# A change to a kernel

A Trainium2 kernel in raw Bass. Each change is traced through the code before it is run; then its result is given, and at the end why.

## The inputs

From the reference program:

~~~python
kernel_name = 'mk_adaln_d1_jaxref_r4_d2d41f'
~~~

The reference program's inputs, by name, type and shape:

~~~text
L0_attn_X: float32 [4, 512, 512]
L0_attn_W_in: float32 [512, 1536]
L0_attn_b_in: float32 [1536]
L0_attn_W_out: float32 [512, 512]
L0_attn_b_out: float32 [512]
L0_attn_gamma: float32 [512]
L0_attn_beta: float32 [512]
L0_ffn_W_up: float32 [512, 512]
L0_ffn_W_down: float32 [512, 512]
L0_ffn_W_gate: float32 [8, 512]
L0_ffn_W_expert: float32 [512, 512]
L0_c: float32 [4, 512]
L0_wmod: float32 [512, 3072]
~~~

## The kernel

This version passes the check below. Parts that the changes do not touch are left out, as marked.

~~~python
import concourse.bass as bass
from concourse import mybir
from contextlib import ExitStack
P = 128
B, S, D = 4, 512, 512
NT = S // P
NC = D // P
ROT = D // 4
NE = 8
NCOMP = 6
EPS = 1e-5
MIN_GATE = 0.25
IDENTITY_WEIGHT = 0.5
COL_GAMMA, COL_BETA, COL_BQ, COL_C, COL_WG = 0, NC, 2 * NC, 3 * NC, 3 * NC + NC * B
COLS = COL_WG + NC * NE
WK, WV, WQ, WO = range(4)
WUP, WEXP, WDOWN = WK, WV, WQ
KV_BANKS = ((0, 1), (2, 3))
Q_BANKS = (4, 5, 0, 1)
O_BANKS = (2, 3, 4, 5)
U_BANKS = (4, 5)
E_BANKS = (0, 1, 2, 3)
D_BANKS = (4, 5)
T_BANKS = (6, 7)
SMALL_BANK = 7
def build(nc, X, cols, ident, rot, w, wmod, brow, out):
    f32 = mybir.dt.float32
    f32r = mybir.dt.float32r
    ALU = mybir.AluOpType
    ACT = mybir.ActivationFunctionType
# ... lines 31 to 34 left out
    ROW_CA, ROW_SA, ROW_GA, ROW_GB = range(4)
    mod_rows = nc.dram_tensor("mod_rows", (4, B, D), f32, kind="Internal").ap()
    ctx = ExitStack()
    with ctx:
        def sb(name, shape, dt=f32):
            return ctx.enter_context(nc.sbuf_tensor(name, shape, dt))
        def sem(name):
            return ctx.enter_context(nc.semaphore(name))
        w_hi = sb("w_hi", [P, 4, NC, D], f32r)
        w_lo = sb("w_lo", [P, 4, NC, D], f32r)
# ... lines 45 to 67 left out
        gate_rows = tmp[0:B, 0:2]
        sign = kv[0:B, :, 1, :]
        gate_abs = tmp[0:B, 2:4]
# ... lines 71 to 107 left out
        ps = ctx.enter_context(nc.psum_tensor("ps", [P, 8, 512], f32))
# ... lines 109 to 113 left out
        sa_w = [sem(f"sa_w{k}") for k in range(NC)]
        wkv_in = [[sem(f"wkv_in{k}{i}") for i in range(2)] for k in range(NC)]
        w_in = [sem(f"w_in{i}") for i in range(7)]
        row_out = sem("row_out")
        ca_in = sem("ca_in")
        ga_in = sem("ga_in")
        gb_in = sem("gb_in")
        waits_done = sem("waits_done")
        cst = sem("cst")
        c_exp = sem("c_exp")
        c_steps = sem("c_steps")
        wg_hi_s = sem("wg_hi_s")
        mod_ps = sem("mod_ps")
        mod_sb = sem("mod_sb")
        whi_kv = sem("whi_kv")
        whi = sem("whi")
        wlo = sem("wlo")
        wlo_k, wlo_v = sem("wlo_k"), sem("wlo_v")
        ident_in = sem("ident_in")
        g2_s = sem("g2_s")
        gate_out = sem("gate_out")
        lg_t = sem("lg_t")
        lg_ps2 = sem("lg_ps2")
        bc_ps = sem("bc_ps")
        afold = sem("afold")
        xst_s, xmv_s, xve_s, xrs_s = (sem(n) for n in ("xst_s", "xmv_s", "xve_s", "xrs_s"))
        xnm_s = sem("xnm_s")
# ... lines 141 to 161 left out
        FREE_NSQ, FREE_RNM, FREE_ACC, FREE_O, FREE_DY = 4, 2, 1, NT, 4
        def wait(eng, s, v):
            if not (isinstance(v, int) and v <= 0):
                eng.wait_ge(s, v)
        def tok(b, t):
            return bass.ds((b * NT + t) * D, D)
        def x_slot(b):
            return xs[:, b * NT * D:(b + 1) * NT * D]
        def wait_apart(eng, s, v):
            eng.wait_ge(s, v)
            eng.sem_inc(waits_done, 1)
        N_CONST = 3 * 16
        W_ORDER = (WK, WV, WQ, WO, WUP, WEXP, WDOWN)
        w_raw = (stage[:, 0, :], stage[:, 1, :], x_slot(2), stage[:, 0, :], stage[:, 1, :], stage[:, 0, :], stage[:, 1, :])
        @block.sync
        def _(sp):
# ... lines 178 to 181 left out
            for k in range(NC):
                sp.dma_start(x_slot(3)[:, k * D:(k + 1) * D], wmod[0][:, k * D:(k + 1) * D]).then_inc(sa_w[k], 16)
            sp.dma_start(x_slot(1), wmod[2]).then_inc(wm_in[2], 16)
            sp.dma_start(gate_bc[:], wmod[4]).then_inc(wm_in[4], 16)
            sp.dma_start(idn[:], ident).then_inc(ident_in, 16)
            sp.wait_ge(mod_ps, 1)
            sp.dma_start(x_slot(2), wmod[5]).then_inc(wm_in[5], 16)
            sp.wait_ge(mod_ps, 2)
            sp.dma_start(x_slot(3), wmod[3]).then_inc(wm_in[3], 16)
            for k in range(NC):
                for i in range(2):
                    sp.dma_start(w_raw[i][:, k * D:(k + 1) * D], w[i][:, k * D:(k + 1) * D]).then_inc(wkv_in[k][i], 16)
            sp.wait_ge(mod_sb, 2)
            sp.dma_start(mod_rows[ROW_CA], rows[:, 0, :]).then_inc(row_out, 16)
            sp.dma_start(mod_rows[ROW_SA], rows[:, 1, :]).then_inc(row_out, 16)
            sp.dma_start(bkv_bc[:].rearrange("p a d -> p (a d)"), brow[0:1, 0:2 * D].to_broadcast([P, 2 * D])).then_inc(const_in, 16)
            sp.dma_start(rot_sb[:], rot).then_inc(const_in, 16)
            sp.dma_start(bo_bc[:], brow[0:1, 2 * D:3 * D].to_broadcast([P, D])).then_inc(const_in, 16)
            sp.wait_ge(mod_sb, 6)
            sp.dma_start(mod_rows[ROW_GA], gate_rows[:, 0, :]).then_inc(gate_out, 16)
            sp.dma_start(mod_rows[ROW_GB], gate_rows[:, 1, :]).then_inc(gate_out, 16)
            def load_x(b):
                sp.wait_ge(x_in, b * 16)
                sp.dma_start(x_slot(b).rearrange("p (t d) -> p t d", t=NT), x_batch[b]).then_inc(x_in, 16)
            def load_modulation(b):
                sp.wait_ge(h1_s, b * NT)
                sp.dma_start(ca_bc[:], mod_rows[ROW_CA, bass.ds(b, 1), :].to_broadcast([P, D])).then_inc(ca_in, 16)
                sp.dma_start(sa_bc[:], mod_rows[ROW_SA, bass.ds(b, 1), :].to_broadcast([P, D])).then_inc(ca_in, 16)
            load_x(1)
            sp.wait_ge(gate_out, 32)
            for b in range(B):
                sp.dma_start(gate_bc[:, b * D:(b + 1) * D],
                             mod_rows[ROW_GA, b:b + 1, :].to_broadcast([P, D])).then_inc(ga_in, 16)
            sp.wait_ge(mod_ps, 5)
            sp.dma_start(w_raw[2], w[2]).then_inc(w_in[2], 16)
            sp.wait_ge(wlo_k, NC)
            sp.dma_start(w_raw[3], w[3]).then_inc(w_in[3], 16)
            sp.wait_ge(row_out, 32)
            load_modulation(1)
            sp.wait_ge(wlo, 1)
            load_x(2)
            sp.wait_ge(mod_ps, 6)
            load_x(3)
            sp.wait_ge(wlo_v, NC)
            sp.dma_start(w_raw[4], w[4]).then_inc(w_in[4], 16)
            with sp.Fori(2, B) as b:
                load_modulation(b)
            sp.wait_ge(wlo, 2)
            sp.dma_start(w_raw[5], w[5]).then_inc(w_in[5], 16)
            sp.wait_ge(wlo, 3)
            sp.dma_start(w_raw[6], w[6]).then_inc(w_in[6], 16)
            sp.wait_ge(o_y, B * NT + FREE_O)
            for b in range(B):
                sp.dma_start(gate_bc[:, b * D:(b + 1) * D],
                             mod_rows[ROW_GB, b:b + 1, :].to_broadcast([P, D])).then_inc(gb_in, 16)
            with sp.Fori(0, B * NT) as i:
                sp.wait_ge(out_s, i + 1)
# ... lines 239 to 241 left out
        @block.gpsimd
        def _(pool):
            def power(dst, src, n, s):
                nc.gpsimd.tensor_tensor(dst, src, expo[:, 0:n], ALU.pow).then_inc(s, 1)
            def rstd_x(g):
                pool.wait_ge(xve_s, g + 1)
                power(xrs[:], xve[:], NT, xrs_s)
            def rstd_h(g, t0, n):
                pool.wait_ge(hve_s, g * NT + t0 + n)
                wait(pool, z_s, g * NT)
                nc.gpsimd.tensor_tensor(hrs[:, t0:t0 + n], hve[:, t0:t0 + n], expo[:, 0:n], ALU.pow).then_inc(hrs_s, n)
            def low_k(k):
                pool.wait_ge(whi_kv, 2 * k + 1)
                nc.gpsimd.tensor_tensor(w_lo[:, WK, k, :], w_raw[0][:, k * D:(k + 1) * D],
                                        w_hi[:, WK, k, :].bitcast(f32), ALU.subtract).then_inc(wlo_k, 1)
            def weight(b, t):
                pool.wait_ge(nsq_s, (b * NT + t) * 2 + 2 + FREE_NSQ)
                power(rnm[:, t % 2, :], nsq[:, t % 2, :], 2, rnm_s)
                pool.wait_ge(rnm_s, b * NT + t + 1 + FREE_RNM)
                nc.gpsimd.tensor_tensor(wgt[:, t % 2:t % 2 + 1], rnm[:, t % 2, 0:1], rnm[:, t % 2, 1:2],
                                        ALU.mult).then_inc(wgt_s, 1)
            def residual(g, t):
                base = (g * NT + t) * 3
                h = h1[:, t * D:(t + 1) * D]
                pool.wait_ge(z_s, g * NT + t + 1)
                nc.gpsimd.tensor_tensor(h, h, bo_bc[:], ALU.add).then_inc(r_s, 1)
                wait_apart(pool, r_s, base + 1)
                nc.gpsimd.tensor_tensor(h, h, gate_bc[:, bass.ds(g * D, D)], ALU.mult).then_inc(r_s, 1)
                wait_apart(pool, r_s, base + 2)
                nc.gpsimd.tensor_tensor(xs[:, tok(g, t)], xs[:, tok(g, t)], h, ALU.add).then_inc(r_s, 1)
            def attention_out(b, t):
                wait_apart(pool, o_y, b * NT + t + 1 + FREE_O)
                if t == 0:
                    wait_apart(pool, r_s, (b * NT + NT) * 3)
                nc.gpsimd.tensor_tensor(xs[:, tok(b, t)], xs[:, tok(b, t)], tmp[:, t, :], ALU.add).then_inc(x2_s, 1)
            def scale_rows(g, t):
                pool.wait_ge(xn_s, g * NT + t + 1)
                pool.wait_ge(r_s, ((g - 1) * NT + t + 1) * 3)
                if t == 0:
                    pool.wait_ge(ca_in, g * 32)
                nc.gpsimd.tensor_tensor(h1[:, t * D:(t + 1) * D], z[:, t, :], ca_bc[:], ALU.mult).then_inc(scaled_s, 1)
            def attention(b, last):
                weight(b, 0)
                residual(b, 1)
                weight(b, 1)
                residual(b, 2)
                rstd_h(b + 1, 0, NT) if last else rstd_x(b + 1)
                weight(b, 2)
                residual(b, 3)
                weight(b, 3)
                if not last:
                    for t in range(NT):
                        scale_rows(b + 1, t)
                    rstd_h(b + 1, 0, 2)
                    rstd_h(b + 1, 2, 2)
                    residual(b + 1, 0)
                for t in range(NT):
                    attention_out(b, t)
            pool.sem_inc(rnm_s, FREE_RNM)
            pool.wait_ge(cst, 4)
            rstd_x(0)
            rstd_h(0, 0, 2)
            rstd_h(0, 2, 2)
            for k in range(NC):
                low_k(k)
            pool.wait_ge(ga_in, B * 16)
            pool.wait_ge(const_in, N_CONST)
            residual(0, 0)
            with pool.Fori(0, B - 1) as b:
                attention(b, False)
            attention(B - 1, True)
            def ffn_out(b, t):
                n = b * NT + t
                wait_apart(pool, d_y, n * 2 + 2 + FREE_DY)
                nc.gpsimd.tensor_tensor(xs[:, tok(b, t)], xs[:, tok(b, t)], tmp[:, t, :], ALU.add).then_inc(out_s, 1)
            with pool.Fori(0, B - 1) as b:
# ... lines 318 to 323 left out
        def _(act):
            def split_hi(i):
                act.wait_ge(w_in[i], 16)
                if i == 4:
                    act.wait_ge(kv_ps, B * NT)
                if i == 6:
                    act.wait_ge(q_ps, B * NC)
                nc.scalar.activation(w_hi[:, W_ORDER[i]].rearrange("p k n -> p (k n)"), w_raw[i], ACT.Copy).then_inc(whi, 1)
            def norm_sums(b, t):
                act.wait_ge(kv_sb, b * NT + t + 1)
                act.wait_ge(rnm_s, b * NT + t - 1 + FREE_RNM)
                for i in range(2):
                    act.wait_ge(nsq_s, (b * NT + t) * 2 + i + FREE_NSQ)
                    nc.scalar.activation(sqj[:], kv[:, t % 2, i, :], ACT.Square,
                                         accum_out=nsq[:, t % 2, i:i + 1]).then_inc(nsq_s, 1)
            def split_hi_kv(k):
                for i in range(2):
                    act.wait_ge(wkv_in[k][i], 16)
                    nc.scalar.activation(w_hi[:, W_ORDER[i], k, :], w_raw[i][:, k * D:(k + 1) * D],
                                         ACT.Copy).then_inc(whi_kv, 1)
            def normalise_x(g, t0, n):
                act.wait_ge(xnm_s, g + 1)
                wait(act, t_ps, g * NC)
                for t in range(t0, t0 + n):
                    nc.scalar.activation(z[:, t, :], xs[:, tok(g, t)], ACT.Identity, bias=xnm[:, t:t + 1],
                                         scale=xrs[:, t:t + 1]).then_inc(xn_s, 1)
            def normalise(g, t0, n):
                act.wait_ge(hnm_s, g * NT + t0 + n)
                if t0 == 0:
                    wait(act, t_ps, g * NC)
                for t in range(t0, t0 + n):
                    src = h1[:, t * D:(t + 1) * D] if first_ln(g) else xs[:, tok(g_off(g), t)]
                    nc.scalar.activation(z[:, t, :], src, ACT.Identity, bias=hnm[:, t:t + 1],
                                         scale=hrs[:, t:t + 1]).then_inc(z_s, 1)
            def t_evac(g, c, ffn, after_q=False):
                n = g * NC + c
                act.wait_ge(t_ps, n + 1)
                if after_q and c < 2:
                    act.wait_ge(q_los, n - 1)
                else:
                    wait(act, t_los, n - 1)
                if ffn:
                    j = bass.ds((g - B) * NC + c, 1)
                    scale, bias = cb_col[:, j], sb_col[:, j]
                else:
                    scale, bias = col[:, COL_GAMMA + c:COL_GAMMA + c + 1], col[:, COL_BETA + c:COL_BETA + c + 1]
                nc.scalar.activation(full[:, c % 2, :], ps[:, T_BANKS[c % 2], :], ACT.Identity,
                                     bias=bias, scale=scale).then_inc(t_full, 1)
                act.wait_ge(t_full, n + 1)
                nc.scalar.activation(t_hi[:, c, :], full[:, c % 2, :], ACT.Copy).then_inc(t_his, 1)
            def q_evac(b, c):
                n = b * NC + c
                act.wait_ge(q_ps, n + 1)
                if c == 0:
                    act.wait_ge(ab_sb, b + 1)
                if c >= 2:
                    act.wait_ge(q_los, n - 1)
                else:
                    act.wait_ge(t_los, n + 3)
                nc.scalar.activation(full[:, c % 2, :], ps[:, Q_BANKS[c], :], ACT.Identity,
                                     bias=ab_col[:, c:c + 1], scale=a_col[:, c:c + 1]).then_inc(q_full, 1)
                act.wait_ge(q_full, n + 1)
                nc.scalar.activation(g_hi[:, c, :], full[:, c % 2, :], ACT.Copy).then_inc(q_his, 1)
            def u_evac(b, c):
                act.wait_ge(u_ps, b * NC + c + 1)
                nc.scalar.activation(g_hi[:, c, :], ps[:, U_BANKS[c % 2], :], ACT.Relu).then_inc(u_his, 1)
            def e_evac(b, t):
                act.wait_ge(e_ps, b * NT + t + 1)
                if t == 0:
                    act.wait_ge(rsum_s, b + 1)
                act.wait_ge(d_y, (b * NT + t - 2) * 2 + 1 + FREE_DY)
                nc.scalar.activation(es[:, t % 2, :], ps[:, E_BANKS[t], :], ACT.Copy,
                                     scale=rsum[:, t:t + 1]).then_inc(es_s, 1)
            def attention(b, last):
                for t in range(NT):
                    if isinstance(b, int) and b == 0 and t == 1:
                        split_hi(2)
                    norm_sums(b, t)
                    if t >= 2 and not last:
                        normalise_x(b + 1, t * 2 - 4, 2)
                if isinstance(b, int) and b == 0:
                    split_hi(3)
                state["first"] = not last
                if last:
                    split_hi(4)
                    split_hi(5)
                    normalise(b + 1, 0, NT)
                for c in range(NC):
                    q_evac(b, c)
                if not last:
                    normalise(b + 1, 0, 2)
                    normalise(b + 1, 2, 2)
                for c in range(NC):
                    if c == 0:
                        act.wait_ge(q_ps, b * NC + NC)
                    t_evac(b + 1, c, last, after_q=True)
            state = {"first": True}
            def first_ln(g):
                return state["first"]
            def g_off(g):
                return g - B
            act.sem_inc(nsq_s, FREE_NSQ)
            act.wait_ge(col_in, 16)
            nc.scalar.activation(sc_t[:, 0, :], col[:, COL_C:COL_C + NC * B], ACT.Exp, scale=-1.0).then_inc(c_exp, 1)
            nc.scalar.activation(wg_r[:, :, 0:NE], col[:, COL_WG:COLS].rearrange("p (k e) -> p k e", k=NC),
                                 ACT.Copy).then_inc(wg_hi_s, 1)
            normalise_x(0, 0, NT)
            normalise(0, 0, 2)
            normalise(0, 2, 2)
            split_hi_kv(0)
            for c in range(NC):
                t_evac(0, c, False)
                if c < NC - 1:
                    split_hi_kv(c + 1)
                if c == 0:
                    act.wait_ge(mod_ps, 5)
                    nc.scalar.activation(gate_rows, ps[0:B, 4:6, :], ACT.Copy, scale=2.0).then_inc(g2_s, 1)
            act.wait_ge(mod_sb, 7)
            attention(0, False)
            with act.Fori(1, B - 1) as b:
                attention(b, False)
            attention(B - 1, True)
            split_hi(6)
            def ffn(b, last):
                act.wait_ge(lg_ps, b + 1)
                nc.scalar.activation(lgt[:], ps[0:2 * NE, SMALL_BANK, :], ACT.Copy).then_inc(lg_t, 1)
                for c in range(NC):
                    u_evac(b, c)
                    if c == 1:
                        act.wait_ge(top_s, b * 5 + 5)
                        nc.scalar.activation(tex[:], tdif[:], ACT.Exp).then_inc(ex_s, 1)
                if not last:
                    normalise(b + B + 1, 0, NT)
                for c in range(NC):
                    if not last:
# ... lines 459 to 471 left out
        def _(dve):
            v = nc.vector
            def split_lo(i):
                dve.wait_ge(whi, i - 1)
                if i == 4:
                    dve.wait_ge(kv_ps, B * NT)
                r = W_ORDER[i]
                v.tensor_tensor(w_lo[:, r].rearrange("p k n -> p (k n)"), w_raw[i],
                                w_hi[:, r].rearrange("p k n -> p (k n)").bitcast(f32), ALU.subtract).then_inc(wlo, 1)
            def x_stats(g, t0, n):
                if t0 == 0:
                    dve.wait_ge(x_in, g * 16 + 16)
                for t in range(t0, t0 + n):
                    v.bn_stats(xst[:, t, :], xs[:, tok(g, t)]).then_inc(xst_s, 1)
            def x_aggr(g):
                for t in range(NT):
                    wait_apart(dve, xst_s, g * NT + t + 1)
                    v.bn_aggr(xmv[:, t, :], xst[:, t, :]).then_inc(xmv_s, 1)
                dve.wait_ge(xmv_s, g * NT + NT)
                v.tensor_scalar(xve[:], xmv[:, :, 1], EPS, None, ALU.add).then_inc(xve_s, 1)
            def x_shift(g):
                dve.wait_ge(xrs_s, g + 1)
                v.scalar_tensor_tensor(xnm[:], xmv[:, :, 0], -1.0, xrs[:], ALU.mult, ALU.mult).then_inc(xnm_s, 1)
            def h_row(g, t):
                n = g * NT + t
                h = h1[:, t * D:(t + 1) * D]
                if isinstance(g, int) and g == 0:
                    dve.wait_ge(scaled0_s, t + 1)
                    v.tensor_tensor(h, h, ps[:, 3, :], ALU.add).then_inc(h1_s, 1)
                else:
                    dve.wait_ge(scaled_s, n + 1 - NT)
                    v.tensor_tensor(h, h, sa_bc[:], ALU.add).then_inc(h1_s, 1)
            def h_stats(g, t):
                dve.wait_ge(h1_s, g * NT + t + 1)
                v.bn_stats(hst[:, t, :], h1[:, t * D:(t + 1) * D]).then_inc(hst_s, 1)
            def x2_rows(g, t):
                if t == 0:
                    wait_apart(dve, x2_s, (g - B + 1) * NT)
                v.bn_stats(hst[:, t, :], xs[:, tok(g - B, t)]).then_inc(hst_s, 1)
            def h_aggr(g, t0, n):
                for t in range(t0, t0 + n):
                    wait_apart(dve, hst_s, g * NT + t + 1)
                    v.bn_aggr(hmv[:, t, :], hst[:, t, :]).then_inc(hmv_s, 1)
                dve.wait_ge(hmv_s, g * NT + t0 + n)
                v.tensor_scalar(hve[:, t0:t0 + n], hmv[:, t0:t0 + n, 1], EPS, None, ALU.add).then_inc(hve_s, n)
            def h_shift(g, t0, n):
                dve.wait_ge(hrs_s, g * NT + t0 + n)
                v.scalar_tensor_tensor(hnm[:, t0:t0 + n], hmv[:, t0:t0 + n, 0], -1.0, hrs[:, t0:t0 + n],
                                       ALU.mult, ALU.mult).then_inc(hnm_s, n)
            def t_split(g, c):
                dve.wait_ge(t_his, g * NC + c + 1)
                v.tensor_tensor(t_lo[:, c, :], full[:, c % 2, :], t_hi[:, c, :].bitcast(f32),
                                ALU.subtract).then_inc(t_los, 1)
            def kv_rows(b, t):
                n = b * NT + t
                pair = KV_BANKS[t % 2]
                dve.wait_ge(kv_ps, n + 1)
                dve.wait_ge(nsq_s, (n - 1) * 2 + FREE_NSQ)
                v.tensor_tensor(kv[:, t % 2], ps[:, pair[0]:pair[0] + 2, :], bkv_bc[:], ALU.add).then_inc(kv_sb, 1)
            def kv_products(b, t):
                n = b * NT + t
                k, val = kv[:, t % 2, 0, :], kv[:, t % 2, 1, :]
                dve.wait_ge(kv_sb, n + 1)
                v.tensor_tensor(cross[:, 0:ROT], k[:, 0:ROT], val[:, ROT:2 * ROT], ALU.mult).then_inc(kcross, 1)
                v.tensor_tensor(cross[:, ROT:2 * ROT], k[:, ROT:2 * ROT], val[:, 0:ROT], ALU.mult).then_inc(kcross, 1)
                dve.wait_ge(kacc, n + FREE_ACC)
                v.tensor_tensor(prod[:, 0:D], k, val, ALU.mult).then_inc(kprod, 1)
                dve.wait_ge(kcross, n * 2 + 2)
                v.tensor_tensor(prod[:, D + ROT:D + 2 * ROT], cross[:, 0:ROT], cross[:, ROT:2 * ROT],
                                ALU.add).then_inc(krot, 1)
                dve.wait_ge(kprod, n + 1)
                v.tensor_tensor(prod[:, D:D + ROT], prod[:, 0:ROT], prod[:, ROT:2 * ROT], ALU.subtract).then_inc(krot, 1)
                dve.wait_ge(krot, n * 3 + 2)
                v.tensor_tensor(prod[:, D:D + 2 * ROT], prod[:, D:D + 2 * ROT], rot_sb[:, t, :],
                                ALU.mult).then_inc(krot, 1)
            def kv_sum(b, t):
                n = b * NT + t
                dve.wait_ge(krot, n * 3 + 3)
                dve.wait_ge(wgt_s, n + 1)
                if t == 0:
                    v.tensor_scalar(acc[:], prod[:], wgt[:, 0:1], None, ALU.mult).then_inc(kacc, 1)
                else:
                    dve.wait_ge(kacc, n + FREE_ACC)
                    v.scalar_tensor_tensor(acc[:], prod[:], wgt[:, t % 2:t % 2 + 1], acc[:],
                                           ALU.mult, ALU.add).then_inc(kacc, 1)
            def a_pairs(b):
                dve.wait_ge(kacc, b * NT + NT + FREE_ACC)
                blocks = acc[:].rearrange("p (g i r) -> p g i r", g=3, i=2)
                v.tensor_tensor(fold[:], blocks[:, 0:3:2, 0, :], blocks[:, 0:3:2, 1, :], ALU.add).then_inc(afold, 1)
                dve.wait_ge(afold, b * 3 + 1)
                v.tensor_tensor(pair[:, 0, :], fold[:, 0, :], fold[:, 1, :], ALU.add).then_inc(afold, 1)
                v.tensor_tensor(pair[:, 1, :], fold[:, 0, :], fold[:, 1, :], ALU.subtract).then_inc(afold, 1)
            def a_evac(b):
                dve.wait_ge(a_ps, b + 1)
                v.tensor_scalar(a_col[:], ps[:, SMALL_BANK, 0:NC], 1.0 - IDENTITY_WEIGHT, IDENTITY_WEIGHT,
                                ALU.mult, ALU.add).then_inc(a_sb, 1)
                dve.wait_ge(a_sb, b + 1)
                v.tensor_tensor(ab_col[:], a_col[:], col[:, COL_BQ:COL_BQ + NC], ALU.mult).then_inc(ab_sb, 1)
            def q_split(b, c):
                dve.wait_ge(q_his, b * NC + c + 1)
                v.tensor_tensor(g_lo[:, c, :], full[:, c % 2, :], g_hi[:, c, :].bitcast(f32),
                                ALU.subtract).then_inc(q_los, 1)
            def o_evac(b, t):
                n = b * NT + t
                dve.wait_ge(o_ps, n + 1)
                v.tensor_tensor(tmp[:, t, :], ps[:, O_BANKS[t], :], gate_bc[:, bass.ds(b * D, D)],
                                ALU.mult).then_inc(o_y, 1)
            def attention(b, last):
                for t in range(NT):
                    kv_rows(b, t)
                    if t > 0:
                        kv_sum(b, t - 1)
                    kv_products(b, t)
                    if t < 2 and not last:
                        x_stats(b + 1, 2 * t, 2)
                        if t == 1:
                            x_aggr(b + 1)
                    elif t == 0:
                        for j in range(NT):
                            x2_rows(B, j)
                        h_aggr(B, 0, NT)
                    elif t == 2 and not last:
                        x_shift(b + 1)
                    elif t == 1:
                        h_shift(B, 0, NT)
                    if isinstance(b, int) and b == 0 and t == 1:
                        split_lo(2)
                kv_sum(b, NT - 1)
                a_pairs(b)
                if isinstance(b, int) and b == 0:
                    split_lo(3)
                if last:
                    a_evac(b)
                    q_split(b, 0)
                    q_split(b, 1)
                    split_lo(4)
                    q_split(b, 2)
                    q_split(b, 3)
                    split_lo(5)
                else:
                    dve.wait_ge(ca_in, b * 32 + 32)
                    h_row(b + 1, 0)
                    h_row(b + 1, 1)
                    a_evac(b)
                    h_stats(b + 1, 0)
                    h_stats(b + 1, 1)
                    q_split(b, 0)
                    h_aggr(b + 1, 0, 2)
                    h_row(b + 1, 2)
                    q_split(b, 1)
                    h_shift(b + 1, 0, 2)
                    h_row(b + 1, 3)
                    h_stats(b + 1, 2)
                    q_split(b, 2)
                    h_stats(b + 1, 3)
                    h_aggr(b + 1, 2, 2)
                    q_split(b, 3)
                    h_shift(b + 1, 2, 2)
                for c in range(NC):
                    t_split(b + 1, c)
                for t in range(NT):
                    o_evac(b, t)
            def guard_gates(done):
                v.tensor_scalar(sign, gate_rows, 0.0, 0.5, ALU.is_ge, ALU.subtract).then_inc(mod_sb, 1)
                v.scalar_tensor_tensor(gate_abs, gate_rows, -1.0, gate_rows, ALU.mult, ALU.max).then_inc(mod_sb, 1)
                dve.wait_ge(mod_sb, done + 2)
                v.scalar_tensor_tensor(gate_rows, gate_abs, 2 * MIN_GATE, sign, ALU.max, ALU.mult).then_inc(mod_sb, 1)
            for s, n in ((kacc, FREE_ACC), (o_y, FREE_O), (d_y, FREE_DY)):
                dve.sem_inc(s, n)
            v.memset(half[:, 0:1], 1.0).then_inc(cst, 1)
            v.memset(half[:, 1:2], 0.5).then_inc(cst, 1)
            v.memset(ones[:], 1.0).then_inc(cst, 1)
            v.memset(expo[:], -0.5).then_inc(cst, 1)
            dve.wait_ge(c_exp, 1)
            v.tensor_scalar(sc_t[:, 1, :], sc_t[:, 0, :], 1.0, None, ALU.add).then_inc(c_steps, 1)
            dve.wait_ge(c_steps, 1)
            v.reciprocal(sc_t[:, 2, :], sc_t[:, 1, :]).then_inc(c_steps, 1)
            dve.wait_ge(c_steps, 2)
            v.tensor_tensor(sc[:], sc_t[:, 2, :], col[:, COL_C:COL_C + NC * B], ALU.mult).then_inc(c_steps, 1)
            dve.wait_ge(wg_hi_s, 1)
            v.tensor_tensor(wg_r[:, :, NE:2 * NE], col[:, COL_WG:COLS].rearrange("p (k e) -> p k e", k=NC),
                            wg_r[:, :, 0:NE].bitcast(f32), ALU.subtract).then_inc(c_steps, 1)
            x_stats(0, 0, NT)
            x_aggr(0)
            dve.wait_ge(mod_ps, 1)
            v.tensor_scalar(rows[:, 0, :], ps[0:B, 0, :], 1.0, None, ALU.add).then_inc(mod_sb, 1)
            x_shift(0)
            dve.wait_ge(mod_ps, 2)
            v.tensor_copy(rows[:, 1, :], ps[0:B, 1, :]).then_inc(mod_sb, 1)
            def scale_row0(t):
                dve.wait_ge(bc_ps, 1)
                dve.wait_ge(xn_s, t + 1)
                v.tensor_tensor(h1[:, t * D:(t + 1) * D], z[:, t, :], ps[:, 2, :], ALU.mult).then_inc(scaled0_s, 1)
            scale_row0(0)
            scale_row0(1)
# ... lines 667 to 670 left out
            h_stats(0, 1)
            h_aggr(0, 0, 2)
            scale_row0(2)
            scale_row0(3)
            h_shift(0, 0, 2)
            h_row(0, 2)
            h_row(0, 3)
            h_stats(0, 2)
            h_stats(0, 3)
            h_aggr(0, 2, 2)
            dve.wait_ge(mod_ps, 4)
            v.tensor_scalar(cb_col[:].rearrange("p (b c) -> p c b", c=NC),
                            ps[:, 0, 0:NC * B].rearrange("p (c b) -> p c b", c=NC), 1.0, None, ALU.add).then_inc(mod_sb, 1)
            h_shift(0, 2, 2)
            for c in range(NC):
                if c == 1:
                    dve.wait_ge(g2_s, 1)
                    guard_gates(3)
                dve.wait_ge(whi_kv, 2 * c + 2)
                v.tensor_tensor(w_lo[:, WV, c, :], w_raw[1][:, c * D:(c + 1) * D],
                                w_hi[:, WV, c, :].bitcast(f32), ALU.subtract).then_inc(wlo_v, 1)
                t_split(0, c)
            dve.wait_ge(mod_ps, 6)
            v.tensor_copy(sb_col[:].rearrange("p (b c) -> p c b", c=NC),
                          ps[:, 1, 0:NC * B].rearrange("p (c b) -> p c b", c=NC)).then_inc(mod_sb, 1)
            dve.wait_ge(const_in, N_CONST)
            dve.wait_ge(row_out, 32)
            attention(0, False)
            with dve.Fori(1, B - 1) as b:
                attention(b, False)
            attention(B - 1, True)
            split_lo(6)
            def routing(b):
                dve.wait_ge(lg_ps2, b + 1)
                v.tensor_copy(lg2[:], ps[:, SMALL_BANK, 0:NT * 2 * NE].rearrange("p (t e) -> p t e", t=NT)).then_inc(lg_s, 1)
                dve.wait_ge(lg_s, b * 2 + 1)
                v.tensor_tensor(lg[:], lg2[:, :, 0:NE], lg2[:, :, NE:2 * NE], ALU.add).then_inc(lg_s, 1)
                wait_apart(dve, lg_s, b * 2 + 2)
                for t in range(NT):
                    v.max(top8[:, t, :], lg[:, t, :]).then_inc(top_s, 1)
                dve.wait_ge(top_s, b * 5 + 4)
                v.tensor_tensor(tdif[:], top8[:, :, 0:2], top8[:, :, 0:1].to_broadcast([P, NT, 2]),
                                ALU.subtract).then_inc(top_s, 1)
            def routing_sum(b):
                dve.wait_ge(ex_s, b + 1)
                v.tensor_tensor(tsum[:], tex[:, :, 0], tex[:, :, 1], ALU.add).then_inc(lg_sum, 1)
                dve.wait_ge(lg_sum, b * 3 + 1)
                v.reciprocal(trec[:], tsum[:]).then_inc(lg_sum, 1)
                dve.wait_ge(lg_sum, b * 3 + 2)
                v.tensor_tensor(trw[:], tex[:], trec[:].rearrange("p (t o) -> p t o", o=1).to_broadcast([P, NT, 2]),
                                ALU.mult).then_inc(lg_sum, 1)
                dve.wait_ge(lg_sum, b * 3 + 3)
                v.tensor_tensor(rsum[:], trw[:, :, 0], trw[:, :, 1], ALU.add).then_inc(rsum_s, 1)
            def u_split(b, c):
                dve.wait_ge(u_his, b * NC + c + 1)
                v.scalar_tensor_tensor(g_lo[:, c, :], ps[:, U_BANKS[c % 2], :], 0.0, g_hi[:, c, :].bitcast(f32),
                                       ALU.max, ALU.subtract).then_inc(u_los, 1)
            def d_evac(b, t, last):
                n = b * NT + t
                y = tmp[:, t, :]
                dve.wait_ge(d_ps, n + 1)
                dve.wait_ge(es_s, n + 1)
                if last:
                    dve.wait_ge(out_s, n - 3)
                v.tensor_tensor(y, ps[:, D_BANKS[t % 2], :], es[:, t % 2, :], ALU.add).then_inc(d_y, 1)
                dve.wait_ge(d_y, n * 2 + 1 + FREE_DY)
                v.tensor_tensor(y, y, gate_bc[:, bass.ds(b * D, D)], ALU.mult).then_inc(d_y, 1)
            def ffn(b, last):
                for c in range(NC):
# ... lines 740 to 762 left out
        def _(pe):
            mm = nc.tensor.matmul
            def three(dst, l_hi, l_lo, r_hi, r_lo, start, stop):
                mm(dst, l_hi, r_hi, start=start, stop=False)
                mm(dst, l_hi, r_lo, start=False, stop=False)
                return mm(dst, l_lo, r_hi, start=False, stop=stop)
            def mod_row(bank, src, sems):
                for k in range(NC):
                    pe.wait_ge(sems[k % len(sems)], 16)
                    last = mm(ps[0:B, bank, :], sc[:, k * B:(k + 1) * B], src[:, k * D:(k + 1) * D],
                              start=(k == 0), stop=(k == NC - 1))
                last.then_inc(mod_ps, 1)
            def mod_col(bank, src, s):
                pe.wait_ge(s, 16)
                for c in range(NC):
                    for k in range(NC):
                        last = mm(ps[:, bank, c * B:(c + 1) * B], src[:, k * D + c * P:k * D + (c + 1) * P],
                                  sc[:, k * B:(k + 1) * B], start=(k == 0), stop=(k == NC - 1))
                last.then_inc(mod_ps, 1)
            def transposes(g, c):
                if c == 0:
                    pe.wait_ge(z_s, g * NT + NT)
                wait(pe, t_full, g * NC + c - 1)
                for t in range(NT):
                    last = nc.tensor.transpose(ps[:, T_BANKS[c % 2], t * P:(t + 1) * P], z[:, t, c * P:(c + 1) * P], idn[:])
                last.then_inc(t_ps, 1)
# ... lines 789 to 803 left out
            def feature_chunk(bank, r, c, s):
                for k in range(NC):
                    last = three(ps[:, bank, :], w_hi[:, r, k, c * P:(c + 1) * P], w_lo[:, r, k, c * P:(c + 1) * P],
                                 t_hi[:, k, :], t_lo[:, k, :], k == 0, k == NC - 1)
                last.then_inc(s, 1)
            def a_sums(b):
                pe.wait_ge(afold, b * 3 + 3)
                a = ps[:, SMALL_BANK, :]
                mm(a[:, 0:1], pair[:, 0, :], half[:, 1:2], start=True, stop=True)
                mm(a[:, 1:2], pair[:, 1, :], half[:, 1:2], start=True, stop=True)
                mm(a[:, 2:3], acc[:, 2 * P:3 * P], half[:, 0:1], start=True, stop=True)
                mm(a[:, 3:4], acc[:, 3 * P:4 * P], half[:, 0:1], start=True, stop=True).then_inc(a_ps, 1)
            def attention(b, last):
                for t in range(NT):
                    kv_tile(b, t)
                for c in range(NC):
                    if c == 2:
                        pe.wait_ge(kv_sb, b * NT + 3)
                    if c == 3:
                        a_sums(b)
                    if c == 0:
                        pe.wait_ge(wlo, 1)
                        pe.wait_ge(t_los, b * NC + NC)
                        pe.wait_ge(o_y, b * NT + FREE_O)
                    feature_chunk(Q_BANKS[c], WQ, c, q_ps)
                for c in range(NC):
                    pe.wait_ge(q_los, b * NC + c + 1)
                    for t in range(NT):
                        if c == 0 and t == 0:
                            pe.wait_ge(kv_sb, b * NT + NT)
                            pe.wait_ge(wlo, 2)
                        if c == 0 and t == 3:
                            pe.wait_ge(q_los, b * NC + 2)
                        done = three(ps[:, O_BANKS[t], :], g_hi[:, c, t * P:(t + 1) * P], g_lo[:, c, t * P:(t + 1) * P],
                                     w_hi[:, WO, c, :], w_lo[:, WO, c, :], c == 0, c == NC - 1)
                        if c == NC - 1:
                            done.then_inc(o_ps, 1)
                    if last:
                        if c == 0:
                            transposes(b + 1, 0)
                        if c < NC - 1:
                            transposes(b + 1, c + 1)
                    elif c == 2:
                        transposes(b + 1, 0)
                        transposes(b + 1, 1)
                    elif c == 3:
                        transposes(b + 1, 2)
                        transposes(b + 1, 3)
# ... lines 852 to 854 left out
            for i in range(2):
                pe.wait_ge(mod_sb, i + 1)
                mm(ps[:, 2 + i, :], ones[:], rows[0:1, i, :], start=True, stop=True).then_inc(bc_ps, 1)
            mod_row(4, x_slot(1), wm_in[2:3])
            mod_col(0, gate_bc[:], wm_in[4])
            mod_row(5, x_slot(2), wm_in[5:6])
            pe.wait_ge(ident_in, 16)
            transposes(0, 0)
            transposes(0, 1)
            mod_col(1, x_slot(3), wm_in[3])
            transposes(0, 2)
            transposes(0, 3)
            pe.wait_ge(mod_sb, 7)
            with pe.Fori(0, B - 1) as b:
                attention(b, False)
            attention(B - 1, True)
            def ffn(b, last):
                pe.wait_ge(t_los, (b + B) * NC + NC)
                for k in range(NC):
                    mm(ps[0:2 * NE, SMALL_BANK, :], wg_r[:, k, :], t_hi[:, k, :], start=(k == 0), stop=False)
                    done = mm(ps[0:NE, SMALL_BANK, :], wg_r[:, k, 0:NE], t_lo[:, k, :], start=False, stop=(k == NC - 1))
                done.then_inc(lg_ps, 1)
                pe.wait_ge(wlo, 3)
                for c in range(NC):
                    if c < 2:
                        pe.wait_ge(o_y, B * NT - 1 + c + FREE_O)
                        pe.wait_ge(d_y, (b * NT + c - 2) * 2 + 1 + FREE_DY)
                    else:
                        pe.wait_ge(u_los, b * NC + c - 1)
                    feature_chunk(U_BANKS[c % 2], WUP, c, u_ps)
                    if c == 0:
                        wait_apart(pe, lg_t, b + 1)
                        for t in range(NT):
                            done = nc.tensor.transpose(ps[:, SMALL_BANK, t * 2 * NE:(t + 1) * 2 * NE],
                                                       lgt[:, t * P:(t + 1) * P], idn[0:2 * NE, 0:2 * NE])
                        done.then_inc(lg_ps2, 1)
                pe.wait_ge(wlo, 4)
                for t in range(NT):
                    for k in range(NC):
                        done = three(ps[:, E_BANKS[t], :], t_hi[:, k, t * P:(t + 1) * P], t_lo[:, k, t * P:(t + 1) * P],
                                     w_hi[:, WEXP, k, :], w_lo[:, WEXP, k, :], k == 0, k == NC - 1)
                    done.then_inc(e_ps, 1)
                if not last:
                    pe.wait_ge(lg_s, b * 2 + 1)
                    transposes(b + B + 1, 0)
                    transposes(b + B + 1, 1)
                for t in range(NT):
# ... lines 902 to 906 left out
                    for k in range(NC):
                        done = three(ps[:, D_BANKS[t % 2], :], g_hi[:, k, t * P:(t + 1) * P], g_lo[:, k, t * P:(t + 1) * P],
                                     w_hi[:, WDOWN, k, :], w_lo[:, WDOWN, k, :], k == 0, k == NC - 1)
                    done.then_inc(d_ps, 1)
                    if t == 0 and not last:
                        transposes(b + B + 1, 2)
# ... lines 913 to 921 left out
    def chunks(m):
        return np.ascontiguousarray(m.reshape(NC, P, -1).transpose(1, 0, 2).reshape(P, -1))
    w_in = a["L0_attn_W_in"].reshape(D, 3, D)[:, :, perm]
# ... lines 925 to 943 left out
def kernel(**inputs):
    import numpy as np
    import concourse.bacc as bacc
    from concourse.bass_utils import run_bass_kernel_spmd
    arrays = layout(inputs)
    nc = bacc.Bacc("TRN2", target_bir_lowering=False, num_devices=1, dynamic_dma_scratch_size=1024)
    args = {k: nc.dram_tensor(f"in_{k}", v.shape, mybir.dt.from_np(v.dtype), kind="ExternalInput").ap()
            for k, v in arrays.items()}
    out = nc.dram_tensor("out_0", (B, S, D), mybir.dt.float32, kind="ExternalOutput").ap()
    build(nc, **args, out=out)
    r = run_bass_kernel_spmd(nc, [{f"in_{k}": v for k, v in arrays.items()}], core_ids=[0])
    return r.results[0]["out_0"]
~~~

## The check

Each version is built for the chip and then run in the instruction-level simulator with its race detector on. The run must end, and the outputs must be finite and agree with the reference within bounds. A version can fail by a data race, a semaphore race, a deadlock, NaN or inf, wrong values, a read of memory that it has not written, or a refusal by the build. The simulator fills memory that was never written with NaN and refuses most reads of bytes that still belong to an earlier tile.

## Change 1, to the kernel above

~~~diff
--- before.py
+++ after.py
@@ -125,7 +125,7 @@
         wg_hi_s = sem("wg_hi_s")
         mod_ps = sem("mod_ps")
         mod_sb = sem("mod_sb")
-        whi_kv = sem("whi_kv")
+        whi_k, whi_v = sem("whi_k"), sem("whi_v")
         whi = sem("whi")
         wlo = sem("wlo")
         wlo_k, wlo_v = sem("wlo_k"), sem("wlo_v")
@@ -191,15 +191,17 @@
             for k in range(NC):
                 for i in range(2):
                     sp.dma_start(w_raw[i][:, k * D:(k + 1) * D], w[i][:, k * D:(k + 1) * D]).then_inc(wkv_in[k][i], 16)
+            sp.wait_ge(mod_ps, 5)
+            sp.dma_start(w_raw[2], w[2]).then_inc(w_in[2], 16)
             sp.wait_ge(mod_sb, 2)
             sp.dma_start(mod_rows[ROW_CA], rows[:, 0, :]).then_inc(row_out, 16)
             sp.dma_start(mod_rows[ROW_SA], rows[:, 1, :]).then_inc(row_out, 16)
+            sp.wait_ge(mod_sb, 5)
+            sp.dma_start(mod_rows[ROW_GA], gate_rows[:, 0, :]).then_inc(gate_out, 16)
+            sp.dma_start(mod_rows[ROW_GB], gate_rows[:, 1, :]).then_inc(gate_out, 16)
             sp.dma_start(bkv_bc[:].rearrange("p a d -> p (a d)"), brow[0:1, 0:2 * D].to_broadcast([P, 2 * D])).then_inc(const_in, 16)
             sp.dma_start(rot_sb[:], rot).then_inc(const_in, 16)
             sp.dma_start(bo_bc[:], brow[0:1, 2 * D:3 * D].to_broadcast([P, D])).then_inc(const_in, 16)
-            sp.wait_ge(mod_sb, 6)
-            sp.dma_start(mod_rows[ROW_GA], gate_rows[:, 0, :]).then_inc(gate_out, 16)
-            sp.dma_start(mod_rows[ROW_GB], gate_rows[:, 1, :]).then_inc(gate_out, 16)
             def load_x(b):
                 sp.wait_ge(x_in, b * 16)
                 sp.dma_start(x_slot(b).rearrange("p (t d) -> p t d", t=NT), x_batch[b]).then_inc(x_in, 16)
@@ -207,13 +209,11 @@
                 sp.wait_ge(h1_s, b * NT)
                 sp.dma_start(ca_bc[:], mod_rows[ROW_CA, bass.ds(b, 1), :].to_broadcast([P, D])).then_inc(ca_in, 16)
                 sp.dma_start(sa_bc[:], mod_rows[ROW_SA, bass.ds(b, 1), :].to_broadcast([P, D])).then_inc(ca_in, 16)
-            load_x(1)
             sp.wait_ge(gate_out, 32)
             for b in range(B):
                 sp.dma_start(gate_bc[:, b * D:(b + 1) * D],
                              mod_rows[ROW_GA, b:b + 1, :].to_broadcast([P, D])).then_inc(ga_in, 16)
-            sp.wait_ge(mod_ps, 5)
-            sp.dma_start(w_raw[2], w[2]).then_inc(w_in[2], 16)
+            load_x(1)
             sp.wait_ge(wlo_k, NC)
             sp.dma_start(w_raw[3], w[3]).then_inc(w_in[3], 16)
             sp.wait_ge(row_out, 32)
@@ -251,7 +251,7 @@
                 wait(pool, z_s, g * NT)
                 nc.gpsimd.tensor_tensor(hrs[:, t0:t0 + n], hve[:, t0:t0 + n], expo[:, 0:n], ALU.pow).then_inc(hrs_s, n)
             def low_k(k):
-                pool.wait_ge(whi_kv, 2 * k + 1)
+                pool.wait_ge(whi_k, k + 1)
                 nc.gpsimd.tensor_tensor(w_lo[:, WK, k, :], w_raw[0][:, k * D:(k + 1) * D],
                                         w_hi[:, WK, k, :].bitcast(f32), ALU.subtract).then_inc(wlo_k, 1)
             def weight(b, t):
@@ -336,11 +336,9 @@
                     act.wait_ge(nsq_s, (b * NT + t) * 2 + i + FREE_NSQ)
                     nc.scalar.activation(sqj[:], kv[:, t % 2, i, :], ACT.Square,
                                          accum_out=nsq[:, t % 2, i:i + 1]).then_inc(nsq_s, 1)
-            def split_hi_kv(k):
-                for i in range(2):
-                    act.wait_ge(wkv_in[k][i], 16)
-                    nc.scalar.activation(w_hi[:, W_ORDER[i], k, :], w_raw[i][:, k * D:(k + 1) * D],
-                                         ACT.Copy).then_inc(whi_kv, 1)
+            def split_hi_k(k):
+                act.wait_ge(wkv_in[k][0], 16)
+                nc.scalar.activation(w_hi[:, WK, k, :], w_raw[0][:, k * D:(k + 1) * D], ACT.Copy).then_inc(whi_k, 1)
             def normalise_x(g, t0, n):
                 act.wait_ge(xnm_s, g + 1)
                 wait(act, t_ps, g * NC)
@@ -395,19 +393,19 @@
                 nc.scalar.activation(es[:, t % 2, :], ps[:, E_BANKS[t], :], ACT.Copy,
                                      scale=rsum[:, t:t + 1]).then_inc(es_s, 1)
             def attention(b, last):
-                for t in range(NT):
-                    if isinstance(b, int) and b == 0 and t == 1:
-                        split_hi(2)
+                state["first"] = not last
+                for t in range(NT):
+                    if isinstance(b, int) and b == 0 and t == 2:
+                        split_hi(3)
                     norm_sums(b, t)
-                    if t >= 2 and not last:
-                        normalise_x(b + 1, t * 2 - 4, 2)
-                if isinstance(b, int) and b == 0:
-                    split_hi(3)
-                state["first"] = not last
+                    if t >= 2:
+                        if last:
+                            normalise(b + 1, t * 2 - 4, 2)
+                        else:
+                            normalise_x(b + 1, t * 2 - 4, 2)
                 if last:
                     split_hi(4)
                     split_hi(5)
-                    normalise(b + 1, 0, NT)
                 for c in range(NC):
                     q_evac(b, c)
                 if not last:
@@ -430,15 +428,13 @@
             normalise_x(0, 0, NT)
             normalise(0, 0, 2)
             normalise(0, 2, 2)
-            split_hi_kv(0)
+            act.wait_ge(mod_ps, 5)
+            nc.scalar.activation(gate_abs, ps[0:B, 4:6, :], ACT.Abs, scale=2.0).then_inc(g2_s, 1)
             for c in range(NC):
+                split_hi_k(c)
                 t_evac(0, c, False)
-                if c < NC - 1:
-                    split_hi_kv(c + 1)
-                if c == 0:
-                    act.wait_ge(mod_ps, 5)
-                    nc.scalar.activation(gate_rows, ps[0:B, 4:6, :], ACT.Copy, scale=2.0).then_inc(g2_s, 1)
-            act.wait_ge(mod_sb, 7)
+            split_hi(2)
+            act.wait_ge(mod_sb, 6)
             attention(0, False)
             with act.Fori(1, B - 1) as b:
                 attention(b, False)
@@ -586,20 +582,19 @@
                         x_stats(b + 1, 2 * t, 2)
                         if t == 1:
                             x_aggr(b + 1)
-                    elif t == 0:
-                        for j in range(NT):
-                            x2_rows(B, j)
-                        h_aggr(B, 0, NT)
-                    elif t == 2 and not last:
+                    elif t < 2:
+                        x2_rows(B, 2 * t)
+                        x2_rows(B, 2 * t + 1)
+                        if t == 1:
+                            h_aggr(B, 0, NT)
+                    elif t == 2 and last:
+                        h_shift(B, 0, NT)
+                    elif t == 2:
                         x_shift(b + 1)
-                    elif t == 1:
-                        h_shift(B, 0, NT)
-                    if isinstance(b, int) and b == 0 and t == 1:
-                        split_lo(2)
+                    if isinstance(b, int) and b == 0 and t == 2:
+                        split_lo(3)
                 kv_sum(b, NT - 1)
                 a_pairs(b)
-                if isinstance(b, int) and b == 0:
-                    split_lo(3)
                 if last:
                     a_evac(b)
                     q_split(b, 0)
@@ -631,11 +626,6 @@
                     t_split(b + 1, c)
                 for t in range(NT):
                     o_evac(b, t)
-            def guard_gates(done):
-                v.tensor_scalar(sign, gate_rows, 0.0, 0.5, ALU.is_ge, ALU.subtract).then_inc(mod_sb, 1)
-                v.scalar_tensor_tensor(gate_abs, gate_rows, -1.0, gate_rows, ALU.mult, ALU.max).then_inc(mod_sb, 1)
-                dve.wait_ge(mod_sb, done + 2)
-                v.scalar_tensor_tensor(gate_rows, gate_abs, 2 * MIN_GATE, sign, ALU.max, ALU.mult).then_inc(mod_sb, 1)
             for s, n in ((kacc, FREE_ACC), (o_y, FREE_O), (d_y, FREE_DY)):
                 dve.sem_inc(s, n)
             v.memset(half[:, 0:1], 1.0).then_inc(cst, 1)
@@ -682,17 +672,26 @@
             v.tensor_scalar(cb_col[:].rearrange("p (b c) -> p c b", c=NC),
                             ps[:, 0, 0:NC * B].rearrange("p (c b) -> p c b", c=NC), 1.0, None, ALU.add).then_inc(mod_sb, 1)
             h_shift(0, 2, 2)
-            for c in range(NC):
-                if c == 1:
-                    dve.wait_ge(g2_s, 1)
-                    guard_gates(3)
-                dve.wait_ge(whi_kv, 2 * c + 2)
-                v.tensor_tensor(w_lo[:, WV, c, :], w_raw[1][:, c * D:(c + 1) * D],
-                                w_hi[:, WV, c, :].bitcast(f32), ALU.subtract).then_inc(wlo_v, 1)
-                t_split(0, c)
+            def split_v(k):
+                raw, hi = w_raw[1][:, k * D:(k + 1) * D], w_hi[:, WV, k, :]
+                dve.wait_ge(wkv_in[k][1], 16)
+                v.tensor_copy(hi, raw).then_inc(whi_v, 1)
+                dve.wait_ge(whi_v, k + 1)
+                v.tensor_tensor(w_lo[:, WV, k, :], raw, hi.bitcast(f32), ALU.subtract).then_inc(wlo_v, 1)
+            split_v(0)
+            dve.wait_ge(mod_ps, 5)
+            v.tensor_scalar(sign, ps[0:B, 4:6, :], 0.0, 0.5, ALU.is_ge, ALU.subtract).then_inc(mod_sb, 1)
+            dve.wait_ge(g2_s, 1)
+            dve.wait_ge(mod_sb, 4)
+            v.scalar_tensor_tensor(gate_rows, gate_abs, 2 * MIN_GATE, sign, ALU.max, ALU.mult).then_inc(mod_sb, 1)
+            t_split(0, 0)
             dve.wait_ge(mod_ps, 6)
             v.tensor_copy(sb_col[:].rearrange("p (b c) -> p c b", c=NC),
                           ps[:, 1, 0:NC * B].rearrange("p (c b) -> p c b", c=NC)).then_inc(mod_sb, 1)
+            for c in range(1, NC):
+                split_v(c)
+                t_split(0, c)
+            split_lo(2)
             dve.wait_ge(const_in, N_CONST)
             dve.wait_ge(row_out, 32)
             attention(0, False)
@@ -864,7 +863,7 @@
             mod_col(1, x_slot(3), wm_in[3])
             transposes(0, 2)
             transposes(0, 3)
-            pe.wait_ge(mod_sb, 7)
+            pe.wait_ge(mod_sb, 6)
             with pe.Fori(0, B - 1) as b:
                 attention(b, False)
             attention(B - 1, True)
~~~

### Trace

1. The hunks in order, without judgement.
- `whi_kv` is replaced by `whi_k` and `whi_v`.
- SP: the `w[2]` load (x_slot(2), `w_in[2]`) moves up behind `mod_ps` 5. The gate stores move ahead of the constant loads and wait `mod_sb` 5, not 6. `load_x(1)` moves behind the `ga_in` loads.
- Pool: `low_k` waits `whi_k`, k+1.
- ACT: `split_hi_k` does WK only. In `attention`, `state["first"]` is set first, `split_hi(3)` moves to t == 2, `split_hi(2)` leaves, and the last `normalise` is spread over t = 2, 3.
- ACT prologue: `gate_abs` is written by `ACT.Abs` from PSUM banks 4 and 5, then `split_hi(2)` follows the t_evacs, with `mod_sb` 6.
- DVE `attention`: `x2_rows`, `h_aggr`, `h_shift` and `split_lo(3)` move.
- DVE prologue: `guard_gates` goes, `split_v` comes, `sign` reads PSUM banks 4 and 5, `sb_col` moves up.
- PE: `mod_sb` 6 for 7.

2. Count of `mod_sb`. Increments are rows 0 (1), rows 1 (2), `cb_col` (3), `sign` (4), `gate_rows` (5), `sb_col` (6), all on DVE, whose queue is strict FIFO by the Trainium skill's PSUM page. `dve.wait_ge(mod_sb, 4)` therefore means `sign` is written; SP's 5 means `gate_rows`; PE's and ACT's 6 mean all. The totals agree.

3. SP's earlier wait on `mod_ps` 5: can it block itself? The printed PE lines give bank 4 as 3, `mod_col(0)` as 4, `mod_row(5)` as 5 and `mod_col(1)` as 6. Their loads, `wm_in[2]`, `[4]`, `[5]`, are issued above the wait, and `mod_sb` 1 and 2 come from DVE without further SP work. No cycle. x_slot(2) held wmod[5], read by `mod_row(5, x_slot(2), ...)`, so `mod_ps` 5 also closes the overwrite by `w[2]`.

4. `sp.wait_ge(mod_sb, 5)` needs `split_v(0)` (`wkv_in[0][1]`, already issued) and `g2_s`. ACT's Abs follows `normalise(0, 2, 2)`, whose `hnm_s` comes from `h_shift(0, 2, 2)`, which DVE runs before `split_v(0)`. That chain runs forward.
`gate_bc` was read by `mod_col(0, gate_bc[:], ...)`, count 4, so the `ga_in` loads are safe after 5. x_slot(1) was read at count 3, so `load_x(1)` is safe too.

5. Prologue interleaving. ACT runs `split_hi_k(c)` then `t_evac(0, c)`. `t_evac(0, 2)` waits `t_los` 1 and `t_evac(0, 3)` waits 2. DVE gives `t_split(0, 0)`, then `sb_col` behind `mod_ps` 6, then `split_v(1)`, `t_split(0, 1)`.
Could `mod_ps` 6 need a later `t_split`? PE issues `mod_col(1, ...)` after `transposes(0, 1)`, which waits `t_full` 0, skipped; `transposes(0, 2)` comes afterwards. It does not.
At the end `split_lo(2)` waits `whi` 1 from `split_hi(2)`, which needs `t_los` 2 only and `w_in[2]`.

6. The weights. WK hi is from ACT, `whi_k` k+1, consumed by `low_k`. WV hi is from DVE `tensor_copy(hi, raw)`, FP32 to `f32r`, with `whi_v` k+1 awaited before the subtraction; this covers the same-engine read-after-write that the Trainium skill's VectorE page warns of.
The tile `w_hi` is `f32r`, and DVE already writes `f32r` into `w_lo`. Whether a plain copy rounds as ACT's Copy did is not stated, but an unrounded copy would leave a zero low part and only the multiply's own precision.
SP's reuse of stage 0 waits `wlo_k` 4: ACT's reads come before `whi_k`, Pool's before `wlo_k`. Reuse of stage 1 waits `wlo_v` 4; both readers are DVE. The start of `kv_tile` is left out, so its waits are not seen.

7. Gate arithmetic. Abs gives |2g|. `sign` is (g >= 0) - 0.5. The result max(|2g|, 0.5) * ±0.5 is ±max(|g|, 0.25), the old value. Shapes are [4, 2, 512] throughout, and each instruction has at most one PSUM tensor input. The scalar-engine page lists abs among the functions in every set.
`gate_abs` is written before `g2_s` and read after it. `sign` lies in `kv`, overwritten by `kv_rows(0, 0)` behind `kv_ps`, which PE begins only after `mod_sb` 6.

8. Do the two reads of banks 4 and 5 collide? ACT reads `ps[0:B, 4:6, :]` after `mod_ps` 5; DVE reads the same bytes after `mod_ps` 5, and `dve.wait_ge(g2_s, 1)` stands after `sign`, not before it. No printed line orders the two.
The Trainium skill's PSUM page says ScalarE and VectorE reads in one bank and quadrant at the same time raise PSUM_COLLISION, so this is a real exposure on hardware. In the earlier version ACT alone read these banks for the gates.
Both accesses are reads, so no value depends on their order. In time, DVE first waits `wkv_in[0][1]`, a load queued behind wmod[5] and the 1 MiB wmod[3], then does two instructions. ACT needs only wmod[5] and its normalises, so the Abs probably ends first. An overlap stays possible; a detector that counts read pairs by bank would object.

9. WAR on banks 4 and 5: PE's next writes there come in `attention`, after `mod_sb` 6. That covers `sign` directly and Abs through `g2_s` then `gate_rows`. Closed.

10. `split_hi(3)` at ACT t = 2, b = 0. `w_in[3]` needs `wlo_k` 4 and SP's `ga_in` and `load_x(1)` issue, none of which needs attention. DVE's `split_lo(3)` follows `kv_rows(0, 2)` and `x_shift(1)`; the latter needs Pool's `rstd_x(1)` after `weight(0, 1)`, hence `norm_sums(0, 1)`, before `split_hi(3)`. `whi` reaches 2 and `wlo` 2 as awaited.

11. Last attention, b = 3. `x2_rows` 0, 1 at t = 0 and 2, 3 at t = 1; `h_aggr` raises `hve_s` to 20. Pool's `rstd_h(4, 0, 4)` stands after `residual(3, 2)` and needs `weight(3, 1)`, `hve_s` 20 and `z_s` 16. `h_shift` at t = 2 raises `hnm_s` to 20.
ACT at t = 2 runs `norm_sums(3, 2)`, then `normalise(4, 0, 2)` waiting `hnm_s` 18 and `t_ps` 16. DVE's `kv_rows(3, 3)` comes after `h_shift` and needs only `norm_sums(3, 2)`. No cycle.
`state["first"]` is already False there, so the source is `xs[:, tok(0, t)]`, covered by `x2_s`. Writing `z` early is covered by `t_ps` 16, since PE has transposed group 3. `hnm` is rewritten behind Pool's `z_s` 16 and `hrs_s`.

12. Weighing. Counts, buffers and the wait graph close; no deadlock or wrong value appears. The riskiest new access is DVE's read for `sign` beside ACT's Abs: its data side closes at `mod_ps` 5, its bank side closes on no line and rests on the two being reads and probably apart in time. The forecast is a pass, with a PSUM bank conflict as the leading alternative.

Verdict before the run: it passes the check (chance of passing: 64 in 100).

### Result

The version failed with a data race.

~~~text
PsumBankConflict: PSUM bank conflict (core 0): Activation READ(ps) and the earlier DVE READ(ps) both use PSUM bank 4, partitions 0-31, and nothing orders them: the earlier instruction is DVE instruction #44 and engine Activation is only synchronized with DVE instructions through #41.
Prior Instruction I-1203 : DVE TensorScalarPtr wait:S[mod_ps]>=5 out=[dt.float32@kv_set+512:[[2048, 4], [1024, 2], [1, 512]]] in=[dt.float32@ps_set+2048:[[4096, 4], [1, 1024]], 0, 0.5] op0=AluOpType.is_ge reverse0=False op1=AluOpType.subtract reverse1=False apply_transpose=False is_tensor_scalar_addr=False is_scalar_tensor_tensor=False is_tensor_tensor_scan=False negate_second_output=False  update:S[mod_sb]++1
Current Instruction I-559 : ACT Activation wait:S[mod_ps]>=5 out=[dt.float32@tmp_set+1024:[[2048, 4], [1, 1024]]] in=[dt.float32@ps_set+2048:[[4096, 4], [1, 1024]], 0, 2, 0] func=ActivationFunctionType.Abs  update:S[g2_s]++1
~~~

## Trying a fix

Step 8 found it: DVE #44 (I-1203) is the `sign` read of bank 4, Activation I-559 the Abs read, both behind `mod_ps` 5. DVE is known only through #41. Moving the `g2_s` wait above `sign` supplies the order, for banks 4 and 5.

~~~diff
--- before.py
+++ after.py
@@ -681,6 +681,6 @@
             split_v(0)
             dve.wait_ge(mod_ps, 5)
+            dve.wait_ge(g2_s, 1)
             v.tensor_scalar(sign, ps[0:B, 4:6, :], 0.0, 0.5, ALU.is_ge, ALU.subtract).then_inc(mod_sb, 1)
-            dve.wait_ge(g2_s, 1)
             dve.wait_ge(mod_sb, 4)
             v.scalar_tensor_tensor(gate_rows, gate_abs, 2 * MIN_GATE, sign, ALU.max, ALU.mult).then_inc(mod_sb, 1)
~~~

Abs raises `g2_s` on completion, so `sign` starts after the other read has ended. No count changes, and DVE already needed this wait before `gate_rows`; ACT's Abs needs `mod_ps` 5 and earlier normalises, never `sign`, so no cycle arises. PE still follows both through `mod_sb` 6. The main risk is a second fault that the first stop hid, in the moved attention work or the DVE copy into `w_hi`. Chance of passing: 83 in 100.

The patched version passed the check.

The pass confirms that ordering DVE's `sign` read behind ACT's Abs cures the conflict, and that no second fault was hidden from this check; the patched version was not run on a chip. The `mod_ps` 5 wait that it keeps is redundant behind `g2_s`, but harmless. It gives up the possible overlap of the two reads. The rest of the change stays, and no other printed line needs the same repair.

## Why change 1 failed

Two engines that access one PSUM bank in one quadrant must be ordered against each other, reads against reads included. The rule comes from the message and the Trainium skill's PSUM page. Before the change only ACT read banks 4 and 5 for the gates, and `guard_gates` worked in SBUF behind `g2_s`.

A chip is exposed too: the page measures ScalarE-read with VectorE-read raising PSUM_COLLISION and returning wrong data when they overlap. Whether these two would overlap on a chip is not run.

The trace in hindsight. Step 8 found the pair and stated "No printed line orders the two", then went wrong in discounting it. It argued "Both accesses are reads, so no value depends on their order", against the page it had just cited, which says colliding reads return wrong data. It also leaned on timing, "the Abs probably ends first"; the run shows DVE's `sign` as the earlier instruction. ACT must first finish `normalise(0, 2, 2)`, which starts only after DVE's `h_shift(0, 2, 2)`, so Abs had no clear head start. The check looks for a missing order, so likely timing could not close it. Step 12 then ranked an open conflict below a pass.

Step 9 closes only the later PE writes, and that holds. Step 3 is sound on `mod_ps`. Step 11 misreads one wait: `kv_rows(3, 3)` waits `nsq_s` 32, which `norm_sums(3, 1)` already meets, so it does not need `norm_sums(3, 2)`; the true wait is weaker, so its finding of no cycle stands. The patched version's pass agrees with that finding.

To carry over. When a change gives a second engine its own read of a PSUM bank in a quadrant that another engine also reads, look for a wait that orders the two reads against each other; a shared wait on the producer orders neither, and read against read still conflicts.
